# A change to a kernel

A Trainium2 kernel in Tile. Each change is traced through the code before it is run; then its result is given, and at the end why.

## The inputs

The reference program's inputs, by name, type and shape:

~~~text
x: float32 [16, 1024, 128]
adj: float32 [16, 1024, 1024]
L0_gnn_W: float32 [128, 256]
L0_gnn_b: float32 [128]
L1_gnn_W: float32 [128, 128]
L1_gnn_b: float32 [128]
L2_gnn_We1: float32 [2, 256, 128]
L2_gnn_be1: float32 [2, 128]
L2_gnn_We2: float32 [2, 128, 1]
L2_gnn_be2: float32 [2, 1]
L2_gnn_Wu1: float32 [2, 256, 256]
L2_gnn_bu1: float32 [2, 256]
L2_gnn_Wu2: float32 [2, 256, 128]
L2_gnn_bu2: float32 [2, 128]
L2_gnn_gamma: float32 [2, 128]
L2_gnn_beta: float32 [2, 128]
L3_gnn_W: float32 [128, 128]
L3_gnn_a: float32 [256, 1]
~~~

## The kernel

This version passes the check below. Parts that the changes do not touch are left out, as marked.

~~~python
from contextlib import ExitStack
from itertools import chain, islice
import concourse.bass as bass
import concourse.tile as tile
from concourse import mybir
from concourse.masks import make_identity
from concourse._compat import with_exitstack
F32 = mybir.dt.float32
F16 = mybir.dt.float16
FP8 = mybir.dt.float8e4
I32 = mybir.dt.int32
AF = mybir.ActivationFunctionType
# ... lines 13 to 56 left out
):
    nc = tc.nc
    B, N, D = x.shape
    P = 128
    T = N // P
    HALF = 512
    NH = N // HALF
# ... lines 64 to 67 left out
    Q = T // NH
# ... lines 69 to 73 left out
    const = ctx.enter_context(tc.tile_pool(name="const", bufs=1))
# ... lines 75 to 114 left out
    w3_sb = const.tile([P, D], F32, name="w3_sb")
    nc.scalar.dma_start(w3_sb, w3)
# ... lines 117 to 124 left out
    wT = w01_sb
    with tc.tile_pool(name="w_ps", bufs=1, space=bass.MemoryType.PSUM) as w_ps:
# ... lines 127 to 129 left out
        nc.vector.tensor_copy(wT, wT_ps)
# ... lines 131 to 151 left out
    class Layers:
        def __init__(self, work, lane, n_scratch, psum, banks):
            self.work, self.lane = work, lane
            self.homes, self.home = [(f"h{lane}", n_scratch)], 0
            self.psum, self.banks, self.turn_of = psum, banks, 0
        def scratch(self, name):
            tag, bufs = self.homes[self.home % len(self.homes)]
            self.home += 1
            more = T if tag == "hc" else 0
            tile = self.work.tile([P, T * P + more], F32, tag=tag, name=name, bufs=bufs)
            return tile[:, : T * P].rearrange("p (t d) -> p t d", d=P)
        def wide(self, name):
            tile = self.work.tile(
                [P, T * (P + 1)], F32, tag=f"h{self.lane}", name=name, bufs=dict(self.homes)[f"h{self.lane}"]
            )
            return tile.rearrange("p (t d) -> p t d", d=P + 1)
        def small(self, shape, tag, name):
            return self.work.tile(shape, F32, tag=f"{tag}{self.lane}", name=name)
# ... lines 170 to 173 left out
        def halves(self, name):
            for h in range(NH):
                ps = self.one(f"{name}_{h}").rearrange("p (t d) -> p t d", d=P)
                yield range(h * Q, (h + 1) * Q), ps
# ... lines 178 to 191 left out
            nc.gpsimd.tensor_tensor(st[:, 2], st[:, 1], half_neg[:, :n], op=OP.pow)
            nc.vector.tensor_scalar(st[:, 0], st[:, 0], 0.5, None, op0=OP.mult)
            return st[:, 2], st[:, 0], st[:, 3]
        def normal(self, src, dst, func, name):
            rstd, mean, less = self.spread(src, name)
            nc.vector.scalar_tensor_tensor(less, mean, -1.0, rstd, op0=OP.mult, op1=OP.mult)
            for t in range(T):
                nc.scalar.activation(
                    dst[:, t], src[:, t], func, scale=rstd[:, t : t + 1], bias=less[:, t : t + 1]
                )
        def transposed(self, src, name, dst=None):
            dst = self.scratch(f"hT_{name}") if dst is None else dst
            for ts, ps in self.halves(f"tp_{name}"):
                for i, t in enumerate(ts):
# ... lines 206 to 215 stand in the diff
                    nc.tensor.matmul(ps[:, i], hT[:, t], w, start=True, stop=True)
                yield slice(ts[0], ts[-1] + 1), ps
        def by_feature(self, hT, w, dst, name):
            for ts, ps in self.halves(f"bf_{name}"):
                sl = slice(ts[0], ts[-1] + 1)
                nc.tensor.matmul(ps, w, hT[:, sl], start=True, stop=True)
                nc.scalar.activation(dst[:, sl], ps, AF.Copy)
        def neighbours(self, mat, z, name):
            ps = self.one(f"nb_{name}")[:, :D]
            for k in range(T):
                nc.tensor.matmul(ps, mat[:, k], z[:, k], start=(k == 0), stop=(k == T - 1))
            return ps
        def both(self, hT, w, name):
            for t in range(0, hT.shape[1], 2):
                ps = self.one(f"bb_{name}_{t}").rearrange("p (t v d) -> p t v d", v=2, d=D)
                for i in range(2):
                    nc.tensor.matmul(
                        ps[:, i].rearrange("p v d -> p (v d)"), hT[:, t + i],
                        w.rearrange("p v d -> p (v d)"), start=True, stop=True,
# ... lines 235 to 247 stand in the diff
                own[:, t], ps, rdeg[:, t : t + 1], own[:, t], op0=OP.mult, op1=OP.add
            )
# ... lines 250 to 260 stand in the diff
                nc.vector.scalar_tensor_tensor(
                    o[:, t], ps, rdeg[:, t : t + 1], b1_bc, op0=OP.mult, op1=OP.add
                )
                yield 2
            nc.vector.scalar_tensor_tensor(o, o, L1_SLOPE, o, op0=OP.mult, op1=OP.max)
            nc.vector.tensor_add(xt, xt, o)
        def update(self, l, xf, xfT, msgT, dst, name):
            h2 = flat(self.scratch(f"h2s_{name}")).rearrange("p (k n) -> p k n", k=KB)
            for kb in range(KB):
                ps = self.one(f"h2_{name}_{kb}")
                for i, src in enumerate((xfT, msgT)):
                    nc.tensor.matmul(
                        ps, wu1_sb[:, l, i, kb * P : (kb + 1) * P], src,
                        start=(i == 0), stop=(i == 1),
# ... lines 275 to 277 left out
            new = self.scratch(f"xn_{name}")[:, :Q]
# ... lines 279 to 286 left out
            for t in range(Q):
                nc.tensor.transpose(ps[:, t], new[:, t], ident)
            nc.vector.tensor_add(dst, ps, xf)
            yield 1
            rstd, mean, _ = self.spread(dst, f"y_{name}")
            for t in range(Q):
                nc.vector.tensor_scalar(
                    dst[:, t], dst[:, t], mean[:, t : t + 1], rstd[:, t : t + 1],
                    op0=OP.subtract, op1=OP.mult,
                )
            yield 2
            nc.vector.tensor_mul(dst, dst, over_t(rows["gamma"][:, l], Q))
            nc.vector.tensor_add(dst, dst, over_t(rows["beta"][:, l], Q))
            yield 1
        def score_terms(self, hT, i, name):
            ps = self.one(f"whc_ps_{name}")
            for t in range(T):
                nc.tensor.matmul(ps[:, t : t + 1], hT[:, t], v3[:, i : i + 1], start=True, stop=True)
            col = self.small([P, T], "wh1", f"whc_{name}")
            nc.vector.tensor_copy(col, ps[:, :T])
            row = self.scratch(f"whr_{name}")
# ... lines 308 to 319 stand in the diff
            for t in range(T):
                at = row(t)
                own = at[:, t * P : (t + 1) * P]
                nc.vector.tensor_add(own, own, ident)
                e = flat(self.scratch(f"e_{name}_{t}"))
                nc.vector.scalar_tensor_tensor(
                    e, wh2, wh1[:, t : t + 1], at, op0=OP.add, op1=OP.mult
                )
                nc.vector.tensor_scalar(at, at, 0.0, L3_NEG, op0=OP.is_le, op1=OP.mult)
                nc.vector.scalar_tensor_tensor(e, e, L3_ALPHA, e, op0=OP.mult, op1=OP.max)
                nc.vector.tensor_add(e, e, at)
                nmax = self.small([P, 1], "nmax", f"nmax_{name}_{t}")
                nc.vector.tensor_reduce(nmax, e, axis=AX.X, op=OP.max, negate=True)
                nc.scalar.activation(e, e, AF.Exp, bias=nmax, accum_out=rsum[:, 0, t : t + 1])
                attT = self.scratch(f"attT_{name}_{t}")
                for ks, ps in self.halves(f"attT_ps_{name}_{t}"):
                    for i, k in enumerate(ks):
# ... lines 337 to 342 left out
            self.layer3_end(xt, o, name)
        def layer3_end(self, xt, o, name):
            neg = self.scratch(f"neg_{name}")
# ... lines 346 to 348 left out
            nc.vector.scalar_tensor_tensor(xt, o, -1.0, xt, op0=OP.add, op1=OP.add)
    OFF = [(t, s) for t in range(T) for s in range(t + 1, T)]
    BUCKETS = OFF + [(s, s) for s in range(T)]
    INDEX = {ts: i for i, ts in enumerate(BUCKETS)}
    RUNS = (
        ((3, 0, 3), (1, 0, 1)), ((2, 0, 2), (7, 4, 6)),
        ((4, 0, 4),), ((5, 0, 4),), ((6, 0, 4),), ((7, 0, 4),),
        ((6, 4, 6), (7, 6, 7), (5, 4, 5)),
    )
    GROUPS = [tuple((t, s) for s, lo, hi in g for t in range(lo, hi)) for g in RUNS]
    DIAG = [tuple((s, s) for s in range(h * Q, (h + 1) * Q)) for h in range(NH)]
    GROUPS = [DIAG[0], *GROUPS, DIAG[1]]
    SECOND = min(k for k, g in enumerate(GROUPS) if any(max(tu) >= Q for tu in g))
    FIRST = max(k for k, g in enumerate(GROUPS) if any(min(tu) < Q for tu in g))
    assert sorted(sum(GROUPS, ())) == sorted(BUCKETS)
    def slots(t, s):
        return (C_DIAG, CK_DIAG) if t == s else (C_OFF, CK_OFF)
    class Batch:
        builds = iter(())
    L3_ROWS = ((0, 3), (3, 6), (6, 8))
# ... lines 369 to 382 stand in the diff
                n = hi - lo
                sums = self.one(f"hp_{name}_{lo}")[:, : n * (D + 1)]
                zero(sums)
                sums = sums.rearrange("p (t d) -> p t d", d=D + 1)
                for k in range(0, T, 2):
                    at = strip(k, lo, hi)
                    e = flat(self.scratch(f"e_{name}_{lo}_{k}"))[:, : 2 * n * P]
                    e = e.rearrange("p (k n) -> p k n", k=2)
                    for i in range(2):
                        if lo <= k + i < hi:
                            own = at[:, i, (k + i - lo) * P : (k + i + 1 - lo) * P]
                            nc.vector.tensor_add(own, own, ident)
                        nc.vector.scalar_tensor_tensor(
                            e[:, i], wh1[:, lo * P : hi * P], wh2[:, k + i : k + i + 1], at[:, i],
                            op0=OP.add, op1=OP.mult,
                        )
# ... lines 399 to 411 stand in the diff
                    nc.scalar.activation(
                        o[:, lo + t], sums[:, t, :D], AF.Copy, scale=rsum[:, 1, lo + t : lo + t + 1]
                    )
            self.sums_seen(rsum, name)
            self.layer3_end(xt, o, name)
        def sums_seen(self, rsum, name):
            seen = self.small([P, T], "seen", f"seen_{name}")
            nc.vector.tensor_tensor(seen, rsum[:, 0], rsum[:, 1], op=OP.max)
            nc.vector.tensor_scalar(seen, seen, SUM_MAX, None, op0=OP.is_le)
            one = self.small([P, 1], "seen1", f"seen1_{name}")
            nc.vector.tensor_reduce(one, seen, axis=AX.X, op=OP.min)
            nc.vector.tensor_tensor(self.fine, self.fine, one, op=OP.min)
    class Edges:
        def __init__(self, stack):
            self.work = stack.enter_context(tc.tile_pool(name="work", bufs=2))
            self.con = stack.enter_context(tc.tile_pool(name="con", bufs=1))
            self.hot = stack.enter_context(tc.tile_pool(name="hot", bufs=1))
# ... lines 429 to 432 left out
                tc.tile_pool(name="psum", bufs=1, space=bass.MemoryType.PSUM)
            )
            own = {"m": ("pre", 2), "a": ("a", 1), "c": ("c", 1)}
            self.m, self.a, self.c = (
                Lane(self.work, v, N_SCRATCH[v], self.psum, [own[v]]) for v in LANES
            )
            self.up = [
                Lane(self.work, "m", N_SCRATCH["m"], self.psum, [(f"acc{h}", 1)]) for h in range(NH)
            ]
            self.own, self.rows_of, self.n_rows = own, {}, 0
# ... lines 443 to 451 left out
        def constants(self):
# ... lines 453 to 463 left out
            i0 = self.a.scratch("i0").bitcast(I32)[:, :Q]
            nc.gpsimd.iota(i0, pattern=[[2, HALF]], base=0, channel_multiplier=0)
            nc.vector.tensor_copy(self.iota2, i0)
            i1 = self.a.scratch("i1").bitcast(I32)[:, 0]
# ... lines 468 to 470 left out
            i2 = self.a.scratch("i2").bitcast(I32)[:, 0, :CK_DIAG]
# ... lines 472 to 488 left out
        def scaled(self):
# ... lines 490 to 492 left out
            w3T = self.a.scratch("w3T")[:, 0]
            ps = self.a.one("w3T")[:, :P]
            nc.tensor.transpose(ps, w3_sb, ident)
# ... lines 496 to 506 left out
        def scale_terms(self):
# ... lines 508 to 517 left out
            mag = self.a.scratch("mag")[:, : 2 * L].rearrange("p (l h) d -> p l h d", h=2)
# ... lines 519 to 556 left out
            for l in range(L):
                turn = self.a.scratch(f"turn_{l}")[:, 0]
# ... lines 559 to 562 left out
        def load(self, lane, src, name):
            r = self.row(lane, name)
            nc.sync.dma_start(r, src)
            return r
        def row(self, lane, name):
            homes = self.rows_of.get(lane, lane)
# ... lines 569 to 571 left out
        def alone(self, lane, others):
            v = lane.lane
            lane.banks = [self.own[w] for w in others or v]
            lane.homes = [(f"h{w}", N_SCRATCH[w]) for w in others or v]
            self.rows_of[v] = others or v
        def columns(self, mat, t):
            return mat[:, t * P : (t + 1) * P].rearrange("(k p) n -> p k n", p=P)
        def kept(self, t, tag, name):
            copy = self.dram.tile([P, T, P], F32, tag=tag, name=name)
            nc.sync.dma_start(copy, t)
            return copy
        def back(self, t, copy):
            nc.sync.dma_start(t, copy)
            return t
        def first(self, b):
            s = self.next = Batch()
# ... lines 588 to 595 stand in the diff
            rdeg = deg[:, 1]
            for t in range(T):
                at = self.load(
                    "a", adj[b, t * P : (t + 1) * P, :].rearrange("p (k n) -> p k n", n=P),
                    f"at_{b}_{t}",
                )
                ct = self.load("a", self.columns(adj[b], t), f"ct_{b}_{t}")
                turned = lane.scratch(f"tn_{b}_{t}")
                nc.scalar.activation(turned, at, AF.Copy, accum_out=deg[:, 0, t : t + 1])
                nc.vector.reciprocal(rdeg[:, t : t + 1], deg[:, 0, t : t + 1])
                for ks, ps in lane.halves(f"tn_{b}_{t}"):
# ... lines 607 to 612 stand in the diff
                    parts.append((INDEX[t, t + 1], t + 1, T))
                for i, lo, hi in parts:
                    nc.vector.tensor_tensor(
# ... lines 616 to 622 stand in the diff
            self.count(s, has, name)
            yield 2
            yield from lane.layer1(
# ... lines 626 to 634 stand in the diff
            pc = self.a.one(f"pc_{name}")
            for i in range(nb):
                nc.tensor.matmul(pc[:, i : i + 1], has[:, i], self.ones16, start=True, stop=True)
            s.cnt = self.work.tile([P, nb], F16, tag="cnt", name=f"cnt_{name}")
            nc.vector.tensor_copy(s.cnt, pc[:, :nb])
            po = self.a.one(f"po_{name}")
            nc.tensor.matmul(po[:, :nb], self.low2, s.cnt, start=True, stop=True)
            s.mid = self.work.tile([P, nb], F32, tag="mid", name=f"mid_{name}")
            s.wid = self.work.tile([P, nb], F32, tag="wid", name=f"wid_{name}")
            end = self.work.tile([P, nb], F32, tag="end", name=f"end_{name}")
            nc.vector.tensor_scalar(s.wid, s.cnt, -1.0, None, op0=OP.add)
            nc.vector.scalar_tensor_tensor(
                s.mid, po[:, :nb], -1.0, s.wid, op0=OP.mult, op1=OP.subtract
            )
# ... lines 649 to 660 left out
            far = self.work.tile([P, HALF], F16, tag="far", name=f"far_{name}")
            nc.scalar.activation(
                far[:, : ck * P], self.iota[t == u][:, : ck * P], AF.Abs, bias=s.mid[:, i : i + 1]
            )
            on = self.hot_tile("on", t, u, ck * P, name)
            nc.vector.tensor_scalar(
                on, far[:, : ck * P], s.wid[:, i : i + 1], None, op0=OP.is_le, saturate=False
            )
            return on
        def turned(self, hot, ck, name):
            ps = self.a.one(name)
            for k in range(ck):
                nc.tensor.matmul(
                    ps[:, k * P : (k + 1) * P], hot[:, k * P : (k + 1) * P], self.eye16,
                    start=True, stop=True,
                )
# ... lines 677 to 683 stand in the diff
                for i, tu in enumerate(grp):
                    b = INDEX[tu]
                    nc.tensor.matmul(
                        pr[:, i], self.low2, s.cnt[:, b : b + 1].to_broadcast([P, P]),
                        start=True, stop=False,
                    )
# ... lines 690 to 701 stand in the diff
                            pq[:, k], on[:, k * P : (k + 1) * P], rank[:, i], start=True, stop=True
                        )
                    omT = self.hot_tile("omT", t, u, ck * P, nm)
                    nc.vector.tensor_tensor(
                        omT.rearrange("p (k m) -> p k m", m=P), pq[:, :ck],
# ... lines 707 to 712 stand in the diff
                    s.on[t, u], s.om[t, u] = on, om
# ... lines 714 to 720 stand in the diff
            )
            for sl, ps in lane.both(xfT, we1_sb[:, l], f"{name}_{h}"):
                nc.vector.tensor_add(ps[:, :, 1], ps[:, :, 1], over_t(self.be1[:, l], 2))
                nc.scalar.activation(parts[:, 0, sl], ps, AF.Copy)
                nc.vector.tensor_sub(parts[:, 1, sl], ps, parts[:, 0, sl])
                yield 1
        def round(self, s, l, name, before, after):
            msg = self.msg = [self.acc(0, f"msg_{name}_0"), None]
            self.late, parts, beside = [], [], before
            old, new = None, self.Group(self, s, l, 0, msg, name)
            def behind(i):
# ... lines 732 to 742 stand in the diff
            for k in range(len(GROUPS)):
                while any(tu not in s.om for g in GROUPS[: k + 2] for tu in g):
                    yield next(s.builds)
                g = new
                g.load_adj()
                if k + 1 < len(GROUPS):
                    new = self.Group(self, s, l, k + 1, msg, name)
                if k == SECOND:
# ... lines 751 to 772 stand in the diff
        class Group:
            def __init__(self, path, s, l, k, msg, name):
                self.path, self.s, self.l, self.xf, self.msg = path, s, l, s.xf, msg
                self.grp, self.name = GROUPS[k], f"{name}_{k}"
                self.diag = self.grp[0][0] == self.grp[0][1]
                self.c, self.ck = slots(*self.grp[0])
                self.nd = 1 if self.diag else 2
                self.rows = self.nd * Q
                self.per = self.rows // J
                self.hid, self.done, self.sc = [], 0, None
                self.runs = []
                for i, (t, u) in enumerate(self.grp):
                    if i and self.grp[i - 1] == (t - 1, u):
                        self.runs[-1][1] = i + 1
                    else:
                        self.runs.append([i, i + 1])
            def load_adj(self):
                adjT = self.s.adjT
                self.adj = self.path.row("m", f"adj_{self.name}")
                for lo, hi in self.runs:
# ... lines 793 to 800 left out
                    if not self.diag:
                        nc.sync.dma_start(
                            self.adj[:, Q + lo : Q + hi],
# ... lines 804 to 807 left out
            def gather(self, i):
                path, c = self.path, self.c
                t, u = self.grp[i]
                on, om = self.s.on[t, u], self.s.om[t, u]
                for d in range(self.nd):
                    pre = path.m.one(f"pre_{self.name}_{i}_{d}")
                    for v, node, hot in ((d, t, on), (1 - d, u, om)):
                        for k in range(2):
                            nc.tensor.matmul(
                                pre[:, :c], path.parts[node // Q][:, k, node % Q, v], hot[:, :c],
                                start=(hot is on and k == 0),
                                stop=(hot is om and k == 1),
                            )
                    if not self.diag:
                        hid = path.work.tile(
                            [P, 2, C_OFF], F16, tag="hid", name=f"hid_{self.name}_{i}_{d}", bufs=N_HID
                        )
                    elif i % 2 == 0:
                        self.two = flat(path.m.scratch(f"hid_{self.name}_{i}")).bitcast(F16).rearrange(
                            "p (i v c) -> p i v c", i=2, v=2
                        )
                        hid = self.two[:, 0]
                    else:
                        hid = self.two[:, 1]
                    nc.scalar.activation(hid[:, 0, :c], pre[:, :c], AF.Relu)
                    nc.vector.scalar_tensor_tensor(
# ... lines 834 to 839 stand in the diff
                while len(self.hid) - self.done >= J:
                    r = self.done // J
                    order = [(1, J - 1)] + [(0, g) for g in range(J)] + [(1, g) for g in range(J - 1)]
                    with ExitStack() as behind:
                        for n, (v, g) in enumerate(order):
                            ins = nc.tensor.matmul(
                                self.sc[g * G : (g + 1) * G, : self.c],
                                self.path.slide[:, self.l, G - 1 - r : 2 * G - 1 - r],
                                self.hid[self.done + g][:, v, : self.c],
                                start=(r == 0 and (v, g) in order[: J]),
                                stop=(r == self.per - 1 and (v, g) in order[J:]),
                            )
                            if n == 0:
                                behind.enter_context(tc.issue_after(ins.ins))
                    self.done += J
            def ends(self):
# ... lines 856 to 862 left out
                for dst, src in parts:
                    nc.scalar.activation(
                        dst, src, AF.Tanh, bias=self.path.be2[:, self.l : self.l + 1],
                        scale=self.path.down[:, self.l : self.l + 1],
                    )
            def scores(self):
# ... lines 869 to 886 left out
                for d in range(self.nd):
                    for i in range(Q):
                        if i % 2 == 0:
                            pair = flat(path.m.scratch(f"val_{name}_{d}_{i}")).rearrange(
# ... lines 891 to 899 left out
            def scatter(self, part):
                each = self.rows // Q
                for j in range(part * each, (part + 1) * each):
                    d, i = j // Q, j % Q
# ... lines 904 to 918 left out
                    if i == Q - 1:
                        upd = self.path.work.tile(
                            [P, Q, P], F32, tag="upd", name=f"upd_{self.name}_{d}"
                        )
                        nc.vector.scalar_tensor_tensor(
                            upd, self.ps[d], S_SCALE, self.adj[:, d * Q : (d + 1) * Q],
# ... lines 925 to 927 left out
            def messages(self, d, upd):
                def message(mb, up, lo, hi):
                    h = lo // Q
                    nc.tensor.matmul(
                        self.msg[h][:, (lo - h * Q) * P : (hi - h * Q) * P],
                        self.xf[mb // Q][:, mb % Q], up,
                        start=False, stop=True, skip_group_check=True,
                    )
                if d:
                    for i, (t, u) in enumerate(self.grp):
                        message(t, upd[:, i], u, u + 1)
                else:
                    for lo, hi in self.runs:
                        t, u = self.grp[lo]
                        message(u, upd[:, lo:hi], t, t + hi - lo)
        def halves_of(self, tile):
            return [tile[:, h * Q : (h + 1) * Q] for h in range(NH)]
        def off(self, msg, dst):
            nc.scalar.activation(flat(dst), msg, AF.Copy, scale=0.5 / S_SCALE)
        def between(self, l, h, msg, old, oldT, xf, copy, name):
# ... lines 948 to 953 stand in the diff
            ps = lane.one(f"tp_{name}").rearrange("p (t d) -> p t d", d=P)
            for t in range(Q):
                nc.tensor.transpose(ps[:, t], xf[:, t], ident)
            nc.scalar.activation(xT, ps, AF.Copy)
            nc.sync.dma_start(copy, xT)
            yield 1
            yield from self.split(lane, l + 1, h, xT, name)
        def main(self, s, b):
            xT = self.back(self.m.scratch(f"xT_{b}"), s.xT)
            self.parts = [None] * NH
            for h, half in enumerate(self.halves_of(xT)):
                yield from self.split(self.m, 0, h, half, f"{b}")
            s.xf, s.xT = self.halves_of(s.xf), self.halves_of(s.xT)
            before = iter(())
            for l in range(L):
                name = f"{b}_{l}"
                if l + 1 == L:
                    yield from self.round(s, l, name, before, lambda: iter(()))
                    break
                xf = [
                    self.work.tile([P, Q, D], F32, tag=f"xf{l + 1}_{h}", name=f"xf_{name}_{h}", bufs=1)
                    for h in range(NH)
                ]
                copy = self.halves_of(
                    self.dram.tile([P, T, P], F32, tag="xT", name=f"xTk_{name}")
                )
                def half(h):
                    return self.between(
                        l, h, self.msg[h], s.xf[h], s.xT[h], xf[h], copy[h], f"{name}_{h}"
                    )
# ... lines 984 to 992 stand in the diff
                at = flat(self.row("c", f"a3_{b}_{lo}_{k}"))[:, : 2 * n].rearrange("p (k n) -> p k n", k=2)
                nc.sync.dma_start(
                    at, s.adjT[k * P : (k + 2) * P, lo * P : hi * P].rearrange("(k p) n -> p k n", p=P)
# ... lines 996 to 1005 stand in the diff
            yield from lane.layer3(xt, strip, self.zero, f"{b}")
            nc.sync.dma_start(out[b].rearrange("(t p) d -> p t d", p=P), xt)
        def run(self):
            self.alone(self.a, "amcam")
            first = self.first(0)
# ... lines 1011 to 1017 stand in the diff
            self.next.builds = first
            done = None
            for b in range(B):
                s = self.next
                lanes = [(self.main(s, b), MAIN_US)]
                if b:
                    self.a.banks = [self.own["a"]]
                    lanes.append((self.last(done, b - 1), LAST_US))
                if b + 1 < B:
                    lanes.append((chain(s.builds, self.first(b + 1)), FIRST_US))
                else:
                    self.c.banks = [self.own["c"], self.own["a"]]
                self.weave(lanes)
                done = s
            self.alone(self.c, "cmamc")
            for _ in self.last(done, B - 1):
                pass
        def weave(self, lanes):
# ... lines 1036 to 1046 stand in the diff
            psum = stack.enter_context(
                tc.tile_pool(name="psum_d", bufs=2, space=bass.MemoryType.PSUM)
            )
            super().__init__(work, "", 12, psum, [("one", 2)])
            self.big = stack.enter_context(tc.tile_pool(name="big_d", bufs=1))
            self.n_row = 0
        def pair_hidden(self, h, aT, col):
            if SPLIT[self.n_row % len(SPLIT)]:
                nc.scalar.activation(h, aT, AF.Relu, bias=col)
            else:
                nc.vector.tensor_scalar(h, aT, col, 0.0, op0=OP.add, op1=OP.max)
            self.n_row += 1
        def edge(self, l, xf, xfT, name):
            aT = self.work.tile([P, T, P], F32, tag="aT", name=f"aT_{name}", bufs=1)
            self.by_feature(xfT, we1_sb[:, l, 0], aT, f"a_{name}")
# ... lines 1062 to 1064 left out
            self.by_feature(xfT, we1_sb[:, l, 1], bT, f"b_{name}")
            bT = flat(bT)
            msg = self.psum.tile([P, NH, HALF], F32, tag="msg", name=f"msg_{name}", bufs=1)
            for mb in range(T):
                sc = self.psum.tile([P, NH, HALF], F32, tag="sc", name=f"sc_{name}_{mb}")
                for r in range(G):
                    hid = []
                    for j in range(J):
                        m = mb * P + j * G + r
                        h = flat(self.scratch(f"hid_{name}_{m}"))
                        self.pair_hidden(h, aT, bT[:, m : m + 1])
                        hid.append(h)
                    for h in range(NH):
# ... lines 1078 to 1089 left out
                for h in range(NH):
                    nc.tensor.matmul(
                        msg[:, h], xf[:, mb], upd[:, h * HALF : (h + 1) * HALF],
                        start=(mb == 0), stop=(mb == T - 1),
                    )
            return msg.rearrange("p h n -> p (h n)")
        def batch(self, b):
            xb = x[bass.ds(b, 1)].rearrange("o (t p) d -> p (o t) d", p=P)
            ob = out[bass.ds(b, 1)].rearrange("o (t p) d -> p (o t) d", p=P)
            ab = adj[bass.ds(b, 1)].rearrange("o (t p) n -> p (o t) n", p=P)
            xt = self.work.tile([P, T, D], F32, tag="x", name="xd", bufs=1)
            nc.sync.dma_start(xt, xb)
            at = self.big.tile([P, T, N], F32, tag="adj", name="adj_d")
            nc.sync.dma_start(at, ab)
            deg = self.work.tile([P, T], F32, tag="deg", name="deg_d")
            nc.vector.tensor_reduce(deg, at, axis=AX.X, op=OP.add)
            rdeg = self.work.tile([P, T], F32, tag="rdeg", name="rdeg_d")
            nc.vector.reciprocal(rdeg, deg)
            adjT = self.adjT = self.big.tile([P, T, N], F32, tag="adjT", name="adjT_d")
            for k in range(T):
                for ts, ps in self.halves(f"aT_d_{k}"):
                    for i, t in enumerate(ts):
                        nc.tensor.transpose(ps[:, i], at[:, t, k * P : (k + 1) * P], ident)
# ... lines 1113 to 1126 stand in the diff
                msgT = self.scratch(f"msgT_{name}")
                nc.vector.tensor_copy(flat(msgT), msg)
                new = self.scratch(f"y_{name}")
                for h in range(NH):
                    sl = slice(h * Q, (h + 1) * Q)
                    for _ in self.update(
                        l, xf[:, sl], xfT[:, sl], msgT[:, sl], new[:, sl], f"{name}_{h}"
                    ):
                        pass
                xf = new
                if l + 1 < L:
                    xfT = self.transposed(xf, f"xf_{name}")
            nc.vector.tensor_add(xt, xt, xf)
            for _ in self.layer3(xt, lambda t: at[:, t], "d"):
                pass
            nc.sync.dma_start(ob, xt)
# ... lines 1143 to 1150 left out
        ps = path.m.one("over_ps")
# ... lines 1152 to 1172 left out
def kernel(**inputs):
# ... lines 1174 to 1176 left out
    from concourse import mybir as _mybir
    from concourse.bass_utils import run_bass_kernel_spmd as _run
# ... lines 1179 to 1184 left out
    for i, (shape, dtype) in enumerate(_OUTS):
# ... lines 1186 to 1192 left out
~~~

## The check

Each version is built for the chip and then run in the instruction-level simulator with its race detector on. The run must end, and the outputs must be finite and agree with the reference within bounds. A version can fail by a data race, a semaphore race, a deadlock, NaN or inf, wrong values, a read of memory that it has not written, or a refusal by the build. The simulator fills memory that was never written with NaN and refuses most reads of bytes that still belong to an earlier tile. Tile gives a tile its slot at its first write; tiles of one tag take their slots in the order in which the code first writes them, while other ready work may be reordered; a deadlock over slots is found when the kernel is built. The race detector takes semaphore waits and drains, with what follows from them, as order. Queue order serves between TensorE's matmuls and transposes, except in the row-tile case below; on another engine it does not order a compute instruction's write after an earlier compute instruction's read, whatever the distance. It also counts as data races, when nothing orders them, two engines on one PSUM bank and 32-partition quadrant, reads included; two matmuls from different row tiles of one tiling mode into one bank and quadrant; and two Pool instructions in which different Q7 cores both read or both write the same 16 partitions, the cores being counted from each operand's start partition. A wait on an engine's compute instruction covers its earlier compute instructions. Most reads of SBUF or PSUM bytes last written under another tensor's name are refused, padding included.

## Change 1, to the kernel above

~~~diff
--- before.py
+++ after.py
@@ -206,10 +206,12 @@
                     nc.tensor.transpose(ps[:, i], src[:, t], ident)
                 nc.scalar.activation(dst[:, ts[0] : ts[-1] + 1], ps, AF.Copy)
             return dst
-        def pre_ln(self, xt, name, dst=None, dstT=None):
+        def pre_ln(self, xt, name, dst=None):
             h = self.scratch(f"h_{name}") if dst is None else dst
             self.normal(xt, h, AF.Relu, name)
-            return self.transposed(h, name, dstT)
+            yield 2
+            self.hT = self.transposed(h, name)
+            yield 2
         def by_node(self, hT, w, name):
             for ts, ps in self.halves(f"bn_{name}"):
                 for i, t in enumerate(ts):
@@ -235,13 +237,13 @@
                     )
                 yield slice(t, t + 2), ps
         def layer0_own(self, xt, name):
-            hT = self.pre_ln(xt, f"0_{name}")
-            z = self.scratch(f"z0_{name}")
-            own = self.scratch(f"own_{name}")
-            for sl, ps in self.both(hT, wT[:, 0:2], f"0_{name}"):
+            yield from self.pre_ln(xt, f"0_{name}")
+            z = self.z = self.scratch(f"z0_{name}")
+            own = self.o = self.scratch(f"own_{name}")
+            for sl, ps in self.both(self.hT, wT[:, 0:2], f"0_{name}"):
                 nc.scalar.activation(z[:, sl], ps[:, :, 1], AF.Copy)
                 nc.vector.tensor_add(own[:, sl], ps[:, :, 0], over_t(b0_bc, 2))
-            return z, own
+                yield 1
         def layer0_tile(self, t, mat, z, own, rdeg, name):
             ps = self.neighbours(mat, z, f"0_{name}_{t}")
             nc.vector.scalar_tensor_tensor(
@@ -250,11 +252,11 @@
         def layer0_end(self, xt, own):
             nc.vector.scalar_tensor_tensor(xt, own, 0.0, xt, op0=OP.max, op1=OP.add)
         def layer1(self, xt, strip, rdeg, name):
-            hT = self.pre_ln(xt, f"1_{name}")
-            yield 6
+            yield from self.pre_ln(xt, f"1_{name}")
             z = self.scratch(f"z1_{name}")
-            for sl, ps in self.by_node(hT, wT[:, 2], f"z1_{name}"):
+            for sl, ps in self.by_node(self.hT, wT[:, 2], f"z1_{name}"):
                 nc.scalar.activation(z[:, sl], ps, AF.Copy)
+                yield 1
             o = self.scratch(f"o1_{name}")
             for t in range(T):
                 ps = self.neighbours(strip(t), z, f"1_{name}_{t}")
@@ -308,12 +310,11 @@
             self.by_feature(hT, v3_bc, row, f"whr_{name}")
             return col, flat(row)
         def layer3(self, xt, row, name):
-            hT = self.pre_ln(xt, f"3_{name}")
-            yield 6
+            yield from self.pre_ln(xt, f"3_{name}")
             wh = self.scratch(f"wh_{name}")
-            for sl, ps in self.by_node(hT, w3_sb, f"wh_{name}"):
+            for sl, ps in self.by_node(self.hT, w3_sb, f"wh_{name}"):
                 nc.scalar.activation(wh[:, sl], ps, AF.Copy)
-            wh1, wh2 = self.score_terms(hT, 0, name)
+            wh1, wh2 = self.score_terms(self.hT, 0, name)
             yield 8
             o = self.scratch(f"o3_{name}")
             rsum = self.small([P, 2, T], "rsum", f"rsum_{name}")
@@ -369,14 +370,14 @@
     class Lane(Layers):
         fine = None
         def layer3(self, xt, strip, zero, name):
-            hT = self.pre_ln(xt, f"3_{name}")
-            yield 6
+            yield from self.pre_ln(xt, f"3_{name}")
             wh = self.wide(f"wh_{name}")
             nc.vector.memset(wh[:, :, D : D + 1], 1.0)
-            for sl, ps in self.by_node(hT, w3_sb, f"wh_{name}"):
+            for sl, ps in self.by_node(self.hT, w3_sb, f"wh_{name}"):
                 nc.scalar.activation(wh[:, sl, :D], ps, AF.Copy)
-            wh2, wh1 = self.score_terms(hT, 1, name)
-            yield 6
+                yield 1
+            wh2, wh1 = self.score_terms(self.hT, 1, name)
+            yield 2
             o = self.scratch(f"o3_{name}")
             rsum = self.small([P, 2, T], "rsum", f"rsum_{name}")
             for lo, hi in L3_ROWS:
@@ -399,13 +400,14 @@
                     nc.vector.scalar_tensor_tensor(e, e, L3_ALPHA, e, op0=OP.mult, op1=OP.max)
                     nc.scalar.activation(e, e, AF.Exp)
                     nc.vector.scalar_tensor_tensor(e, at, 0.0, e, op0=OP.is_gt, op1=OP.mult)
+                    yield 0.4 * n
                     for i in range(2):
                         for t in range(n):
                             nc.tensor.matmul(
                                 sums[:, t], e[:, i, t * P : (t + 1) * P], wh[:, k + i, : D + 1],
                                 start=False, stop=True, skip_group_check=True,
                             )
-                    yield 1.2 * n
+                        yield 0.4 * n
                 nc.vector.tensor_copy(rsum[:, 0, lo:hi], sums[:, :, D])
                 nc.vector.reciprocal(rsum[:, 1, lo:hi], rsum[:, 0, lo:hi])
                 for t in range(n):
@@ -588,8 +590,11 @@
             lane, name = self.a, f"{b}"
             xt = self.work.tile([P, T, D], F32, tag="x", name=f"x_{b}")
             nc.sync.dma_start(xt, x[b].rearrange("(t p) d -> p t d", p=P))
-            z, own = lane.layer0_own(xt, name)
-            yield 8
+            for _ in lane.layer0_own(xt, name):
+                if b:
+                    yield 1.3
+            z, own = lane.z, lane.o
+            yield 0
             s.adjT = self.dram.tile([N, N], F32, tag="adjT", name=f"adjT_{b}", bufs=3)
             has = self.work.tile([P, len(BUCKETS), P], FP8, tag="has", name=f"has_{b}", bufs=1)
             deg = self.work.tile([P, 2, T], F32, tag="deg", name=f"deg_{b}")
@@ -607,6 +612,7 @@
                     for i, k in enumerate(ks):
                         nc.tensor.transpose(ps[:, i], at[:, k], ident)
                     nc.scalar.activation(turned[:, ks[0] : ks[-1] + 1], ps, AF.Copy)
+                    yield 1
                 nc.sync.dma_start(self.columns(s.adjT, t), turned)
                 parts = [(INDEX[t, t], t, t + 1)]
                 if t + 1 < T:
@@ -616,7 +622,6 @@
                         has[:, i : i + hi - lo], ct[:, lo:hi], turned[:, lo:hi],
                         op=OP.logical_or, saturate=False,
                     )
-                yield 2
                 lane.layer0_tile(t, ct, z, own, rdeg, name)
                 yield 2
             lane.layer0_end(xt, own)
@@ -626,9 +631,9 @@
                 xt, lambda t: self.load("a", self.columns(s.adjT, t), f"l1_{b}_{t}"), rdeg, name
             )
             s.xf = self.work.tile([P, T, D], F32, tag="xf0", name=f"xf0_{b}", bufs=1)
-            s.xT = self.kept(lane.pre_ln(xt, f"2_{name}", dst=s.xf), "xT", f"xT0_{b}")
+            yield from lane.pre_ln(xt, f"2_{name}", dst=s.xf)
+            s.xT = self.kept(lane.hT, "xT", f"xT0_{b}")
             s.x = self.kept(xt, "x", f"xk_{b}")
-            yield 6
             yield from self.build(s, has, name)
         def count(self, s, has, name):
             nb, no = len(BUCKETS), len(OFF)
@@ -677,7 +682,7 @@
             return ps
         def build(self, s, has, name):
             s.on, s.onT, s.om, s.omT = {}, {}, {}, {}
-            yield 0
+            yield None
             for g, grp in enumerate(GROUPS):
                 c, ck = slots(*grp[0])
                 pr = self.a.one(f"pr_{name}_{g}").rearrange("p (k m) -> p k m", m=P)
@@ -690,12 +695,15 @@
                     nc.tensor.matmul(pr[:, i], has[:, b], self.tri2, start=False, stop=True)
                 rank = self.work.tile([P, Q, P], F16, tag="rank", name=f"rank_{name}_{g}")
                 nc.scalar.activation(rank, pr, AF.Copy)
+                yield 0.5
                 for i, (t, u) in enumerate(grp):
                     nm = f"{name}_{t}_{u}"
                     on = self.rows_hot(s, t, u, nm)
+                    yield 0.1
                     pn = self.turned(on, ck, f"pn_{nm}")
                     onT = self.hot_tile("onT", t, u, ck * P, nm)
                     nc.scalar.activation(onT, pn[:, : ck * P], AF.Copy, saturate=False)
+                    yield 0.35
                     pq = self.a.one(f"pq_{nm}").rearrange("p (k m) -> p k m", m=P)
                     for k in range(ck):
                         nc.tensor.matmul(
@@ -707,6 +715,7 @@
                         self.odd[t == u][:, :, None].to_broadcast([P, ck, P]),
                         op=OP.is_equal, saturate=False,
                     )
+                    yield 0.35
                     pm = self.turned(omT, ck, f"pm_{nm}")
                     om = self.hot_tile("om", t, u, c, nm)
                     nc.scalar.activation(om, pm[:, :c], AF.Copy, saturate=False)
@@ -714,7 +723,7 @@
                     s.onT[t, u], s.omT[t, u] = (
                         v.rearrange("p (k n) -> p k n", n=P) for v in (onT, omT)
                     )
-                    yield 1.3
+                    yield 0.35
         def split(self, lane, l, h, xfT, name):
             self.parts[h] = parts = self.work.tile(
                 [P, 2, Q, 2, D], F16, tag=f"part{h}", name=f"part_{name}_{h}", bufs=1
@@ -732,11 +741,14 @@
                 if i == 0 and old:
                     old.scores()
                     parts.extend((old, part) for part in range(Q))
+                    yield 0.3
                 elif parts:
                     g, part = parts.pop(0)
                     g.scatter(part)
+                    yield 0.6
                 if len(self.late) > 1:
                     self.late.pop(0)()
+                    yield 0.5
             def flush():
                 while self.late:
                     self.late.pop(0)()
@@ -751,22 +763,25 @@
                     yield from beside
                     msg[1] = self.acc(1, f"msg_{name}_1")
                 for i in range(Q):
-                    g.gather(i)
+                    yield from g.gather(i)
                     if i == 0 and parts:
                         h, part = parts.pop(0)
                         h.scatter(part)
-                    behind(i)
+                        yield 0.6
+                    yield from behind(i)
                     g.dots()
-                    yield 2.8
-                    if (k, i) == (FIRST + 2, 1):
+                    yield 0.2
+                    if (k, i) == (FIRST + 1, Q - 1):
+                        beside = after()
+                        yield from islice(beside, 1)
+                    elif (k, i) == (FIRST + 2, 1):
                         flush()
-                        beside = after()
-                    yield from islice(beside, 2)
+                    if (k, i) < (FIRST + 1, Q - 1) or (k, i) >= (FIRST + 2, 1):
+                        yield from islice(beside, 2)
                 g.ends()
                 old = g
             for i in range(Q + 2):
-                behind(i)
-                yield 1
+                yield from behind(i)
                 yield from islice(beside, 2)
             flush()
             yield from beside
@@ -834,6 +849,7 @@
                         hid[:, 1, :c], pre[:, :c], 0.0, hid[:, 0, :c], op0=OP.max, op1=OP.subtract
                     )
                     self.hid.append(hid)
+                    yield 0.6
             def dots(self):
                 if self.sc is None:
                     self.sc = self.path.bank("sc", f"sc_{self.name}")
@@ -948,6 +964,7 @@
             lane = self.up[h]
             xT, msgT = self.halves_of(lane.scratch(f"xm_{name}"))
             self.back(xT, oldT)
+            yield 0
             self.off(msg, msgT)
             yield from lane.update(l, old, xT, msgT, xf, name)
             xT = lane.scratch(f"xfT_{name}")[:, :Q]
@@ -984,9 +1001,7 @@
                 yield from self.round(s, l, name, before, lambda: half(0))
                 before = half(1)
                 s.xf, s.xT = xf, copy
-            s.pairs = [self.c.scratch(f"xm_{b}_{h}") for h in range(NH)]
-            for h in range(NH):
-                self.off(self.msg[h], s.pairs[h][:, Q:])
+            s.msg = self.msg
         def last(self, s, b):
             def strip(k, lo, hi):
                 n = (hi - lo) * P
@@ -996,10 +1011,14 @@
                 )
                 return at
             lane = self.c
+            pairs = [self.halves_of(lane.scratch(f"xm_{b}_{h}")) for h in range(NH)]
+            for h, (xT, msgT) in enumerate(pairs):
+                self.back(xT, s.xT[h])
+                self.off(s.msg[h], msgT)
+            yield 0
             new = lane.scratch(f"y_{b}")
             for h, dst in enumerate(self.halves_of(new)):
-                xT, msgT = self.halves_of(s.pairs[h])
-                self.back(xT, s.xT[h])
+                xT, msgT = pairs[h]
                 yield from lane.update(L - 1, s.xf[h], xT, msgT, dst, f"{b}_{L - 1}_{h}")
             xt = self.back(self.work.tile([P, T, D], F32, tag="x", name=f"xb_{b}"), s.x)
             nc.vector.tensor_add(xt, xt, new)
@@ -1011,7 +1030,7 @@
             next(first)
             self.scaled()
             for us in first:
-                if us == 0:
+                if us is None:
                     break
             self.alone(self.a, "")
             self.a.banks = [self.own["c"], self.own["a"]]
@@ -1036,11 +1055,12 @@
             out_of = [[0.0, i, gen, us] for i, (gen, us) in enumerate(lanes)]
             while out_of:
                 least = min(out_of, key=lambda v: v[:2])
-                us = next(least[2], None)
-                if us is None:
+                us = next(least[2], least)
+                if us is least:
+                    print("LANE", least[1], least[0] * least[3], [v[0] for v in out_of])
                     out_of.remove(least)
                 else:
-                    least[0] += us / least[3]
+                    least[0] += (us or 0) / least[3]
     class Pairs(Layers):
         def __init__(self, stack):
             work = stack.enter_context(tc.tile_pool(name="work_d", bufs=2))
@@ -1113,14 +1133,18 @@
                     nc.scalar.activation(
                         adjT[:, k, ts[0] * P : (ts[-1] + 1) * P], flat(ps), AF.Copy
                     )
-            z, own = self.layer0_own(xt, "d")
+            for _ in self.layer0_own(xt, "d"):
+                pass
+            z, own = self.z, self.o
             for t in range(T):
                 self.layer0_tile(t, at[:, :, t * P : (t + 1) * P], z, own, rdeg, "d")
             self.layer0_end(xt, own)
             for _ in self.layer1(xt, lambda t: adjT[:, :, t * P : (t + 1) * P], rdeg, "d"):
                 pass
             xf = self.scratch("xf_d")
-            xfT = self.pre_ln(xt, "2_d", dst=xf)
+            for _ in self.pre_ln(xt, "2_d", dst=xf):
+                pass
+            xfT = self.hT
             for l in range(L):
                 name = f"d_{l}"
                 msg = self.edge(l, xf, xfT, name)
~~~

### Trace

1. The hunks, in order.
- `pre_ln` becomes a generator. It leaves its result in `self.hT` and loses `dstT`.
- `layer0_own` becomes a generator and leaves `self.z` and `self.o`.
- `layer1` and both `layer3` versions use `yield from self.pre_ln` and gain yields. The strip loop of `Lane.layer3` yields inside its bodies, with `sums` and `e` live.
- `first` drains `layer0_own` and yields only when b > 0. A yield per half replaces a later one, and the second `pre_ln` is drained.
- `build` yields `None` as its marker and yields more finely (tags rank, on, onT, omT, om, and lane a's banks).
- `behind` and `gather` become generators. `after()` starts at `(FIRST + 1, Q - 1)`.
- `between` gains `yield 0` after the load of `xT`.
- `main` no longer evacuates the last `msg`. `last` does it, from `s.msg`, into scratch of lane c.
- `run` tests `us is None`. `weave` uses `least` as its sentinel and prints.
- `Pairs.batch` drains the generators.

2. Callers of the new generators. The printed calls of `pre_ln` are in `layer0_own`, `layer1`, the two `layer3` versions, `first` and `Pairs.batch`. Each one uses `yield from` or a draining `for`. `g.gather(i)` and both calls of `behind(i)` use `yield from`. `layer0_own` is drained in `first` and in `Pairs.batch`, so no body is silently skipped.

3. Could `self.hT`, `self.z` or `self.o` be overwritten by another lane? They sit on the Lane object. Lane a is driven by one sequence, `chain(s.builds, self.first(b + 1))`. `main` may also advance `s.builds`, but that is the same generator object, and `first(1)` begins only once it is exhausted. Lane c is driven by `last` alone. In `first`, `z, own = lane.z, lane.o` is taken at once after the drain, and `layer1` uses `self.hT` before the next `pre_ln` replaces it. Closed.

4. The marker. For b = 0 the loop over `layer0_own` yields nothing, so `next(first)` stops at `yield 0`, after z and own are written, as the old `yield 8` did. `self.scaled()` runs there. The loop then runs to the only printed `None`, in `build`, and breaks. The `yield 0` was already consumed and could not match `None` anyway. For b > 0 the `None` reaches `weave`: `us = next(least[2], least)` gives `None`, which is not `least`, and `(us or 0)` adds nothing. Without the new sentinel the lane would have ended there. `main` takes `next(s.builds)` only for missing `om`. For b = 0 that is after the marker; for later b the `first` lane has finished in the previous weave, so `om` is full. Closed.

5. Partial builds. Can `main` see a pair with `on` but no finished `om`? `s.on[t, u], s.om[t, u] = on, om` comes after `om` is written, and `onT` and `omT` are set before the next yield. The guard tests `s.om`. At each new yield `pr`, `pn` or `pq` has already been read into `rank`, `onT` or `omT`, so no bank of lane a is left with an unread result.

6. The round, with Q = 4. `GROUPS` has 9 entries. Group 2 holds (4,7), so SECOND = 2. Groups 3 to 6 pair 0..3 with 4..7, so FIRST = 6. Group 7 is (4,6),(5,6),(6,7),(4,5) and group 8 is the second diagonal.
At (7,3) `beside = after()` advances once: `between` takes `xm` scratch, loads `xT` and stops at `yield 0`, before `self.off(msg, msgT)`. At (8,0) neither branch moves it, because (8,0) is not below (7,3) and not at or above (8,1). At (8,1) `flush()` runs, then `islice(beside, 2)` issues `off`.
Is msg[0] complete there? Group 6 is scattered over `behind(1..3)` in k = 7, and its last part at (8,0). Its late messages are issued by `behind(0)` at (8,0) and by `flush`. Groups 7 and 8 have both indices at 4 or above and write only msg[1]. The read follows all writes of msg[0].

7. Does `after()` drop work still in the old `beside`? `yield from beside` at k = 2 exhausted `before`. For the last layer `after` gives `iter(())`, and `islice` of it is empty. For half(1), passed as `before`, its arguments, `self.msg[1]` among them, are evaluated at `before = half(1)`. Its `off` is issued at or before k = 2, and acc 1 is requested only after the drain. Closed.

8. Scratch tag `hm`, with `xm` taken early. The old order around group 8 was hidden tile A, four `val` tiles of group 7, `xm`, `h2s`. The new order is `xm`, A, four vals, `h2s`. Could `xm` starve something it needs? `xm` is freed by the update's matmuls, which need group 6's late message into msg[0] and an `h2s` slot. The vals are freed by scatters of group 7, which do not need `xm`. A is freed after hidden tile B in both orders. The set live at `h2s` is the same as before: xm, A and the unscattered vals. `N_SCRATCH` is left out, but this order adds no mutual wait.

9. The moved `off` of the last layer. `s.msg = self.msg` keeps the list. `round` later binds a new list in `msg = self.msg = [...]`, and msg[1] was put into the old list in place. Who next writes the acc banks? `main` of b + 1 does, in `round`. In `weave` every lane starts at 0.0. Main runs first, to the first yield of `split`, in lane m's bank, and moves above 0. `last` is then least and issues both `back` and both `off` before `yield 0`. The new `acc(0)` is requested later in the code, so it waits for the release of the old tile, and the reader waits on nothing of the new batch. For the final batch nothing uses acc between `main` and `last`.
The reads run on ScalarE from PSUM into SBUF. The Trainium skill's PSUM page warns that two engines on one bank and quadrant collide with no arbitration in hardware. Here the writer is TensorE on the same tile and finishes first by dependency, which Tile turns into semaphores.

10. The bytes of `pairs`. `halves_of` splits each scratch tile into xT and msgT, 4 blocks each. `back` writes the first half and `off` the second, both before `lane.update` reads them. In the old code these were `s.pairs[h][:, Q:]` and the same first half. The shapes agree: `flat(dst)` is 512 columns, as `msg` is.

11. Final-batch homes. The `xm` tiles now follow `alone(self.c, "cmamc")`, so they and later scratch rotate over hc, hm, ha, hm, hc with another phase. In earlier batches the whole of `last` runs in hc alone, so spreading over three tags eases the live set. The other lanes have ended. `wide` still looks up `hc` in `dict(self.homes)`, which is present. Closed so far as the printed lines show.

12. `Lane.layer3`. `sums` was already held across `yield 1.2 * n`. The new yields in the strip loop lie after the making of `e`, before its matmuls and after those of each `i`, all in lane c. No other `one` of that lane is requested until the strip range ends. In the last weave, lane a's bank is shared with `c.banks`, but `first` is absent there. In the first weave of a larger B, `last` is absent.

13. Shared tags across lanes. `x` has two slots: `x_{b+1}` and `xb_{b-1}` are the two live users in one weave. The `hot` tiles are reused between batches; their bufs are left out. The yields of `first` add up nearly as before (7.8 against 8, 4 against 4 per strip, about 1.28 against 1.3 per pair), so the lanes keep their relative pace. No new operand form or larger tile appears.

14. Weighing. No fault was found. The riskiest new access is the read of `s.msg` in `last`, during the next batch's weave. It is closed by the `yield 0` placed after both `off` calls, with `last` at time 0 when main has already advanced. The remaining doubt is a cycle over slots with unseen counts in hm or the hot tags. A pass is expected.

Verdict before the run: it passes the check (chance of passing: 84 in 100).

### Result

The version passed the check.

## Why change 1 passed

A near version deadlocked:

~~~text
DeadlockException: Deadlock detected!
Tile xb_1_12039 (needed by I-12040, InstDMACopy from kernel.py::586) is waiting for a slot of tag 'x' of pool 'work' (bufs=2); all of that tag's slots are held by x_3_10647, xb_0_7405.
Tile a3_0_6_2_10170 (needed by I-10171, InstDMACopy from kernel.py::1013) is waiting for a slot of tag 'rowc' of pool 'work' (bufs=1); all of that tag's slots are held by a3_0_6_0_10086.
Tile e_0_6_0_10088 (needed by I-10089, InstTensorScalarPtr from kernel.py::396) is waiting for a slot of tag 'hc' of pool 'work' (bufs=5); all of that tag's slots are held by o3_0_7934, wh_0_7669, whr_0_7833, xm_1_0_10073, xm_1_1_10074.
[cut]
~~~

From that version to this one:

~~~diff
--- before.py
+++ after.py
@@ -1002,9 +1002,5 @@
                 before = half(1)
                 s.xf, s.xT = xf, copy
-            s.pairs = [self.c.scratch(f"xm_{b}_{h}") for h in range(NH)]
-            for h in range(NH):
-                xT, msgT = self.halves_of(s.pairs[h])
-                self.back(xT, s.xT[h])
-                self.off(self.msg[h], msgT)
+            s.msg = self.msg
         def last(self, s, b):
             def strip(k, lo, hi):
@@ -1016,7 +1012,12 @@
                 return at
             lane = self.c
+            pairs = [self.halves_of(lane.scratch(f"xm_{b}_{h}")) for h in range(NH)]
+            for h, (xT, msgT) in enumerate(pairs):
+                self.back(xT, s.xT[h])
+                self.off(s.msg[h], msgT)
+            yield 0
             new = lane.scratch(f"y_{b}")
             for h, dst in enumerate(self.halves_of(new)):
-                xT, msgT = self.halves_of(s.pairs[h])
+                xT, msgT = pairs[h]
                 yield from lane.update(L - 1, s.xf[h], xT, msgT, dst, f"{b}_{L - 1}_{h}")
             xt = self.back(self.work.tile([P, T, D], F32, tag="x", name=f"xb_{b}"), s.x)
~~~

The riskiest place is lane c's scratch, tag `hc`, shared by `last(b - 1)` in the weave and whatever `main(b)` takes from it. The near version takes two tiles at the end of `main`: `s.pairs = [self.c.scratch(f"xm_{b}_{h}") ...]`. Its message shows the result. All 5 `hc` slots are held by `o3_0`, `wh_0`, `whr_0`, `xm_1_0` and `xm_1_1`, and `e_0_6_0` waits. The `xm_1` tiles are released only by `lane.update` in `last(1)`, which comes after `last(0)` in the code. `last(0)` needs `e_0_6_0` to finish its rows (6, 8). The waits on `rowc` and `x` likely follow from that.

The passing version stores only `s.msg = self.msg` in `main` and takes `pairs` at the start of `last`. Lane c's scratch is then requested by one sequence, and none for b is held while `last(b - 1)` runs. Both `off` calls stand before the first yield of `last`, so the PSUM reads come early, and the later `acc` tiles wait for them.

The kernel before the change also took `s.pairs` in `main`; likely its lane pacing let `last` get past its needs first (not run). The rule is from the message and the code: a tag's slots must not all be held by tiles whose release depends on the waiter, by data or by the order in which the tag's tiles take their slots.

On a chip. No chip run of this version is shown, and a pass in the simulator leaves that open.

The trace in hindsight. The forecast was right; step 9 decided the PSUM side of the move, but no step set `xm` of batch b against `last(b - 1)` in `hc`, the danger the move removes.

Step 11 is false: "later scratch rotate over hc, hm, ha, hm, hc with another phase". `self.home += 1` counts both `xm` calls either way, so only the `xm` tiles move.

Step 13 is false: "so the lanes keep their relative pace". The sums it gives for `first` are right, though it leaves out the second `pre_ln`, which falls from 6 to 4; `layer3` in `last` falls from 6 + 6 to 4 + 2 + 2, and a diagonal gather step from 2.8 to at most 2.2.

Step 14 is wrong to say that the read is "closed by the `yield 0`": both `off` calls stand before any yield of `last`, so they would come as early without it.

Step 8 guessed with `N_SCRATCH` and the scatter lines left out, and step 13 left the hot tags' bufs open; the pass settles both for the build.

To carry over. When interleaved generators share a scratch tag, check whether one takes tiles whose release comes only after another's remaining requests for that tag, above all when the yields that pace them change.
